# A change to a kernel

A Trainium2 kernel in Tile for eight cores. Each change is traced through the code before it is run; then its result is given, and at the end why.

## The reference

~~~python
import numpy as np
import jax
import jax.numpy as jnp
def _softmax(x, axis=-1):
    return jax.nn.softmax(x, axis=axis)
def _gelu(x):
    return jax.nn.gelu(x, approximate=True)
def _silu(x):
    return jax.nn.silu(x)
def _sigmoid(x):
    return jax.nn.sigmoid(x)
def _layernorm(x, axis=-1, eps=1e-05):
    m = jnp.mean(x, axis=axis, keepdims=True)
    v = jnp.var(x, axis=axis, keepdims=True)
    return (x - m) / jnp.sqrt(v + eps)
def _scatter_add(tgt, idx, src, axis=0):
    return tgt.at[idx].add(src)
def _segment_sum(src, seg, n):
    return jax.ops.segment_sum(src, seg, n)
kernel_name = 'mk_xattn_ffn_d1_seqx_r2_bac3b0'
def setup_float32(seed: int=0):
    np.random.seed(seed)
    _w = jnp.asarray
    def _rec_inputs():
        import jax
        import jax.numpy as jnp
        _rk = jax.random.key(0)
        x = -0.0002928 + 1 * jax.random.normal(jax.random.fold_in(_rk, 1), (8, 512, 512), jnp.float32)
        _lenS = 512 - jax.random.randint(jax.random.fold_in(_rk, 7), (8,), 0, max(1, 512 // 4) + 1, jnp.int32)
        _lenS2 = 512 - jax.random.randint(jax.random.fold_in(_rk, 8), (8,), 0, max(1, 512 // 4) + 1, jnp.int32)
        _ctx_1024P = jax.random.normal(jax.random.fold_in(_rk, 11), (8, 16, 512), jnp.float32)
        _ctx_1024c = jax.random.dirichlet(jax.random.fold_in(_rk, 511), 0.3 * jnp.ones((16,), jnp.float32), (8, 512))
        _ctx_1024t = jnp.einsum('bsk,bkd->bsd', _ctx_1024c, _ctx_1024P)
        _ctx_1024t = _ctx_1024t * jax.lax.rsqrt(jnp.mean(jnp.square(_ctx_1024t)) + 1e-12) * 0.953939
        ctx_1024 = -1.39393e-06 + 0.999914 * (_ctx_1024t + 0.3 * jax.random.normal(jax.random.fold_in(_rk, 611), (8, 512, 512), jnp.float32))
        return (x, ctx_1024)
    x, ctx_1024 = _rec_inputs()
    def _L0_xattn_setup():
        import jax, jax.numpy as jnp
        import numpy as np
        B, T, N_EMBD, N_HEAD = (2, 1024, 512, 16)
        HEAD = N_EMBD // N_HEAD
        WINDOW = 64
        key = jax.random.key(0)
        kq, kk, kv, kw = jax.random.split(key, 4)
        q = jax.random.normal(kq, (B, T, N_EMBD), dtype=jnp.float32)
        k = jax.random.normal(kk, (B, T, N_EMBD), dtype=jnp.float32)
        v = jax.random.normal(kv, (B, T, N_EMBD), dtype=jnp.float32)
        W_proj = jax.random.normal(kw, (N_EMBD, N_EMBD), dtype=jnp.float32) * (1.0 / np.sqrt(N_EMBD))
        b_proj = jnp.zeros((N_EMBD,), dtype=jnp.float32)
        return {'q': q, 'k': k, 'v': v, 'W_proj': W_proj, 'b_proj': b_proj}
    _L0_xattn_all = _L0_xattn_setup()
    _L0_xattn_in = {k: v for k, v in _L0_xattn_all.items() if k in ('W_proj', 'b_proj')}
    del _L0_xattn_all
    def _L0_ffn_setup():
        import jax, jax.numpy as jnp
        import numpy as np
        from jax import lax
        T, B, I, M, O = (128, 64, 512, 512, 512)
        def _xavier(key, shape):
            fan_out, fan_in = shape
            limit = float(np.sqrt(6.0 / (fan_in + fan_out)))
            return jax.random.uniform(key, shape, jnp.float32, -limit, limit)
        key = jax.random.key(0)
        ks = jax.random.split(key, 9)
        x = jax.random.normal(ks[0], (T, B, I), jnp.float32)
        return {'x': x, 'wf': _xavier(ks[1], (M, I)), 'uf': _xavier(ks[2], (M, M)), 'bf': jnp.zeros((M,), jnp.float32), 'wi': _xavier(ks[3], (M, I)), 'ui': _xavier(ks[4], (M, M)), 'bi': jnp.zeros((M,), jnp.float32), 'wc': _xavier(ks[5], (M, I)), 'uc': _xavier(ks[6], (M, M)), 'bc': jnp.zeros((M,), jnp.float32), 'wo': _xavier(ks[7], (O, I)), 'uo': _xavier(ks[8], (O, M)), 'bo': jnp.zeros((O,), jnp.float32), 'in_c': jnp.zeros((M,), jnp.float32)}
    _L0_ffn_all = _L0_ffn_setup()
    _L0_ffn_in = {k: v for k, v in _L0_ffn_all.items() if k in ('wf', 'uf', 'bf', 'wi', 'ui', 'bi', 'wc', 'uc', 'bc', 'wo', 'uo', 'bo', 'in_c')}
    del _L0_ffn_all
    return {'x': x, 'ctx_1024': ctx_1024, 'L0_xattn_W_proj': _L0_xattn_in['W_proj'], 'L0_xattn_b_proj': _L0_xattn_in['b_proj'], 'L0_ffn_wf': _L0_ffn_in['wf'], 'L0_ffn_uf': _L0_ffn_in['uf'], 'L0_ffn_bf': _L0_ffn_in['bf'], 'L0_ffn_wi': _L0_ffn_in['wi'], 'L0_ffn_ui': _L0_ffn_in['ui'], 'L0_ffn_bi': _L0_ffn_in['bi'], 'L0_ffn_wc': _L0_ffn_in['wc'], 'L0_ffn_uc': _L0_ffn_in['uc'], 'L0_ffn_bc': _L0_ffn_in['bc'], 'L0_ffn_wo': _L0_ffn_in['wo'], 'L0_ffn_uo': _L0_ffn_in['uo'], 'L0_ffn_bo': _L0_ffn_in['bo'], 'L0_ffn_in_c': _L0_ffn_in['in_c']}
def reference_float32(x, ctx_1024, L0_xattn_W_proj, L0_xattn_b_proj, L0_ffn_wf, L0_ffn_uf, L0_ffn_bf, L0_ffn_wi, L0_ffn_ui, L0_ffn_bi, L0_ffn_wc, L0_ffn_uc, L0_ffn_bc, L0_ffn_wo, L0_ffn_uo, L0_ffn_bo, L0_ffn_in_c):
    import jax
    import jax.numpy as jnp
    def _L0_xattn_ref(q, k, v, W_proj, b_proj):
        import jax, jax.numpy as jnp
        import numpy as np
        B, T, N_EMBD, N_HEAD = (2, 1024, 512, 16)
        HEAD = N_EMBD // N_HEAD
        WINDOW = 64
        Bsz, Tlen, _ = q.shape
        qh = q.reshape(Bsz, Tlen, N_HEAD, HEAD).transpose(0, 2, 1, 3)
        kh = k.reshape(Bsz, Tlen, N_HEAD, HEAD).transpose(0, 2, 1, 3)
        vh = v.reshape(Bsz, Tlen, N_HEAD, HEAD).transpose(0, 2, 1, 3)
        scale = 1.0 / np.sqrt(HEAD)
        scores = jnp.einsum('bhqd,bhkd->bhqk', qh, kh) * scale
        idx = jnp.arange(Tlen)
        dist = jnp.abs(idx[None, :] - idx[:, None])
        scores = jnp.where(dist[None, None] > WINDOW, -jnp.inf, scores)
        attn = jax.nn.softmax(scores, axis=-1)
        y = jnp.einsum('bhqk,bhkd->bhqd', attn, vh)
        y = y.transpose(0, 2, 1, 3).reshape(Bsz, Tlen, N_EMBD)
        return y @ W_proj.T + b_proj
    def _L0_ffn_ref(x, wf, uf, bf, wi, ui, bi, wc, uc, bc, wo, uo, bo, in_c):
        import jax, jax.numpy as jnp
        import numpy as np
        from jax import lax
        T, B, I, M, O = (128, 64, 512, 512, 512)
        def _xavier(key, shape):
            fan_out, fan_in = shape
            limit = float(np.sqrt(6.0 / (fan_in + fan_out)))
            return jax.random.uniform(key, shape, jnp.float32, -limit, limit)
        batch = x.shape[1]
        c0 = jnp.broadcast_to(in_c, (batch, in_c.shape[0]))
        def step(c, xt):
            ft = jax.nn.sigmoid(xt @ wf.T + c @ uf.T + bf)
            it = jax.nn.sigmoid(xt @ wi.T + c @ ui.T + bi)
            gt = jnp.tanh(xt @ wc.T + c @ uc.T + bc)
            c = ft * c + it * gt
            return (c, None)
        c_final, _ = lax.scan(step, c0, x)
        h = jnp.tanh(jnp.einsum('tbi,oi->tbo', x, wo) + c_final @ uo.T + bo)
        return h
    x = x + _L0_xattn_ref(_layernorm(x, axis=-1), ctx_1024, ctx_1024, L0_xattn_W_proj, L0_xattn_b_proj)
    x = x + _L0_ffn_ref(_layernorm(x, axis=-1), L0_ffn_wf, L0_ffn_uf, L0_ffn_bf, L0_ffn_wi, L0_ffn_ui, L0_ffn_bi, L0_ffn_wc, L0_ffn_uc, L0_ffn_bc, L0_ffn_wo, L0_ffn_uo, L0_ffn_bo, L0_ffn_in_c)
    return x
_drawn_inputs = setup_float32
def setup_float32(seed=0):
    import zlib
    import numpy as np
    out = dict(_drawn_inputs(seed))
    spreads = {'L0_xattn_b_proj': (0.0, 0.1),
     'L0_ffn_bf': (0.0, 0.8),
     'L0_ffn_bi': (0.0, 0.783),
     'L0_ffn_bc': (0.0, 0.1),
     'L0_ffn_bo': (0.0, 0.1),
     'L0_ffn_in_c': (0.0, 0.8)}
    factors = {}
    for name, (base, spread) in spreads.items():
        noise = np.random.default_rng([zlib.crc32(name.encode()), seed]).standard_normal(out[name].shape)
        drawn = base * np.exp(spread * noise) if base else spread * noise
        out[name] = jnp.asarray(drawn.astype(out[name].dtype))
    for name, factor in factors.items():
        out[name] = (out[name] * factor).astype(out[name].dtype)
    return out
def setup_inputs():
    return {k: jnp.asarray(v).astype(jnp.bfloat16) for k, v in setup_float32(0).items()}
def reference(**inputs):
    out = reference_float32(**{k: v.astype(jnp.float32) for k, v in inputs.items()})
    return jax.tree.map(lambda v: v.astype(jnp.bfloat16), out)
~~~

## The kernel

This version passes the check below.

~~~python
import concourse.bass as bass
from concourse import mybir
from concourse.expressions import smax, smin
from concourse.replica_groups import get_cc_xor_peer_info
BF = mybir.dt.bfloat16
F32 = mybir.dt.float32
AF = mybir.ActivationFunctionType
ALU = mybir.AluOpType
AX = mybir.AxisListType
NEG = -1.0e30
SC = 32 ** -0.5
def input_shard_spec():
    return {"x": (None, ("core_a", "core_b", "hbm"), None)}
def kernel(tc, ins, outs):
    nc = tc.nc
    out = outs[0]
    x_in, ctx = ins["x"], ins["ctx_1024"]
    from contextlib import ExitStack
    with ExitStack() as es:
        P1 = es.enter_context(tc.tile_pool(name="p1", bufs=1))
        W2 = es.enter_context(tc.tile_pool(name="w2", bufs=2))
        W4 = es.enter_context(tc.tile_pool(name="w4", bufs=4))
        PS = es.enter_context(tc.tile_pool(name="ps", bufs=1, space=bass.MemoryType.PSUM))
        def psum(tag, bufs):
            return PS.tile([128, 512], F32, name=tag, tag=tag, bufs=bufs)
        pid = nc.sync.partition_id()
        vpid = nc.vector.partition_id()
        gpid = nc.gpsimd.partition_id()
        wtok = smin(smax(pid - 1, 0), 5) * 64
        gtok = smin(smax(gpid - 1, 0), 5) * 64
        moff = 128 - (smin(vpid, 1) + smax(vpid - 6, 0)) * 64
        order = es.enter_context(ExitStack())
        order.enter_context(tc.manual_schedule(engines={
            mybir.EngineType.PE, mybir.EngineType.Activation, mybir.EngineType.DVE, mybir.EngineType.Pool,
            mybir.EngineType.SP}))
        xs = P1.tile([128, 4, 512], BF, name="xs")
        kT = [P1.tile([128, 4, 192], BF, name=f"kT{b}") for b in range(8)]
        QA = [P1.tile([128, 2, 4, 2, 128], BF, name=f"QA{i}") for i in range(2)]
        vA = P1.tile([128, 8, 512], BF, name="vA")
        vB = P1.tile([128, 8, 4, 128], BF, name="vB")
        bpb = P1.tile([128, 512], BF, name="bpb")
        wpn = P1.tile([128, 4, 512], BF, name="wpn")
        wpp = P1.tile([128, 4, 4, 4, 32], BF, name="wpp")
        wpT = P1.tile([128, 4, 512], BF, name="wpT")
        qx = P1.tile([128, 4, 512], BF, name="qx")
        xT2 = P1.tile([128, 4, 4, 128], BF, name="xT2")
        x1b = P1.tile([128, 4, 512], BF, name="x1b")
        mhalf = P1.tile([128, 1], F32, name="mhalf")
        ident = P1.tile([128, 128], BF, name="ident")
        mt = P1.tile([128, 320], BF, name="mt")
        msk = P1.tile([128, 2, 192], BF, name="msk")
        b3 = P1.tile([128, 12], BF, name="b3")
        c0 = P1.tile([128, 4], BF, name="c0")
        bb = P1.tile([128, 12, 64], BF, name="bb")
        sA = [P1.tile([128, 4, 64], BF, name=f"s{i}") for i in range(2)]
        bo1 = P1.tile([1, 512], BF, name="bo1")
        bo2 = P1.tile([1, 512], BF, name="bo2")
        ones1 = P1.tile([1, 128], BF, name="ones1")
        every = P1.tile([128, 4, 7, 512], BF, name="every")
        warm = P1.tile([128, 1], F32, name="warm")
        def pbf(tag):
            return PS.tile([128, 1024], BF, name=tag, tag=tag, bufs=1)
        xsrc = x_in.rearrange("(bp b2) s d -> (b2 s) bp d", b2=2)
        def load_kT(b):
            nc.sync.dma_start_transpose(out=kT[b][:], in_=ctx[b, bass.ds(wtok, 192), :])
        def load_vb(eng, tok, b):
            for ty in range(2):
                eng.dma_start(
                    out=vB[ty * 64:ty * 64 + 64, b, :, ty * 64:ty * 64 + 64],
                    in_=ctx[b, bass.ds(tok + 128, 64), :].rearrange("k (g t d) -> k g t d", g=4, t=2)[:, :, ty, :])
        WT = {}
        def load_w(n):
            t = P1.tile([128, 4, 512], BF, name="T" + n)
            nc.sync.dma_start_transpose(out=t[:], in_=ins["L0_ffn_" + n][:, :])
            WT[n] = t
        def load_va(b0):
            nc.sync.dma_start(out=vA[:, b0:b0 + 2, :],
                              in_=ctx[b0:b0 + 2, bass.ds(wtok, 128), :].rearrange("b k d -> k b d"))
        nc.scalar.dma_start(out=xs[:, 0:1, :], in_=xsrc[:, 0:1, :])
        load_kT(0)
        load_va(0)
        load_vb(nc.sync, wtok, 0)
        load_kT(1)
        load_vb(nc.sync, wtok, 1)
        nc.sync.dma_start(out=wpn[:], in_=ins["L0_xattn_W_proj"][:, :].rearrange("(c p) f -> p c f", p=128))
        load_kT(2)
        load_va(2)
        load_kT(3)
        nc.sync.dma_start(out=bpb[:], in_=ins["L0_xattn_b_proj"][:].partition_broadcast(128))
        for n in ("wf", "wi", "wc"):
            load_w(n)
        with nc.allow_non_contiguous_dma("tiny bias loads"):
            for i, n in enumerate(("bf", "bi", "bc")):
                nc.sync.dma_start(out=b3[:, 4 * i:4 * i + 4], in_=ins["L0_ffn_" + n][:].rearrange("(c p) -> p c", p=128))
            nc.sync.dma_start(out=c0[:], in_=ins["L0_ffn_in_c"][:].rearrange("(c p) -> p c", p=128))
        nc.sync.dma_start(out=bo1[:], in_=ins["L0_ffn_bo"][:].unsqueeze(0))
        load_kT(4)
        load_va(4)
        for n in ("uf", "ui", "uc"):
            load_w(n)
        load_kT(5)
        load_kT(6)
        load_va(6)
        load_kT(7)
        load_w("wo")
        load_w("uo")
        nc.vector.memset(warm[:], 0.0)
        nc.scalar.activation(warm[:], warm[:], AF.Exp)
        nc.scalar.dma_start(out=xs[:, 1:4, :], in_=xsrc[:, 1:4, :])
        nc.vector.memset(mhalf[:], -0.5)
        nc.vector.memset(ones1[:], 1.0)
        nc.vector.memset(QA[0][:], 0.0)
        nc.vector.memset(QA[1][:], 0.0)
        nc.gpsimd.memset(ident[:], 1.0)
        nc.gpsimd.affine_select(out=ident[:], in_=ident[:], pattern=[[1, 128]], compare_op=ALU.is_equal,
                                fill=0.0, base=0, channel_multiplier=-1)
        def make_mask():
            nc.gpsimd.memset(mt[:], 0.0)
            for p0 in (0, 64):
                v = mt[p0:p0 + 64, :]
                nc.gpsimd.affine_select(out=v, in_=v, pattern=[[1, 320]], compare_op=ALU.is_ge, fill=NEG,
                                        base=-64, channel_multiplier=-1)
                nc.gpsimd.affine_select(out=v, in_=v, pattern=[[-1, 320]], compare_op=ALU.is_ge, fill=NEG,
                                        base=192, channel_multiplier=1)
        def ln_stats(src, mul, tag):
            st = W2.tile([128, 6], F32, name="st", tag="st" + tag)
            nc.vector.bn_stats(st[:], src)
            mv = W2.tile([128, 2], F32, name="mv", tag="mv" + tag)
            nc.vector.bn_aggr(mv[:], st[:])
            r = W2.tile([128, 2], F32, name="r", tag="r" + tag)
            nc.vector.tensor_scalar(r[:, 1:2], mv[:, 1:2], 1e-5, mul, op0=ALU.add, op1=ALU.mult)
            nc.gpsimd.tensor_tensor(out=r[:, 0:1], in0=r[:, 1:2], in1=mhalf[:], op=ALU.pow)
            return mv, r
        def ln1_norm(bp, mv, r, eng):
            eng.tensor_scalar(qx[:, bp, :], xs[:, bp, :], mv[:, 0:1], r[:, 0:1], op0=ALU.subtract, op1=ALU.mult)
        def make_q(bp):
            mi = pbf("mi")
            for h in range(4):
                nc.tensor.transpose(mi[:, h * 128:h * 128 + 128], qx[:, bp, h * 128:h * 128 + 128], ident[:])
            qT = W2.tile([128, 4, 2, 64], BF, name="qT", tag="qT")
            qf = qT[:].rearrange("p h b q -> p (h b q)")
            if bp:
                nc.scalar.copy(qf, mi[:, 0:512])
            else:
                nc.vector.tensor_copy(qf, mi[:, 0:512])
            for j in range(4):
                rows = slice(32 * j, 32 * j + 32)
                dst = QA[bp % 2][rows, j // 2, :, :, (j % 2) * 64:(j % 2) * 64 + 64]
                (nc.gpsimd if bp else nc.vector).tensor_copy(dst, qT[rows])
        live = {}
        def scores(u):
            b, g = u // 4, u % 4
            qa, b2 = QA[(b // 2) % 2], b % 2
            S = psum("S", 2)[:, 0:384].rearrange("p (t k) -> p t k", t=2)
            nc.tensor.matmul(S[:, 0], lhsT=qa[:, 0, g, b2, :], rhs=kT[b][:, g, :], start=True, stop=True)
            nc.tensor.matmul(S[:, 1, 0:64], lhsT=qa[:, 1, g, b2, :], rhs=kT[b][:, g, 128:192], start=True, stop=True)
            nc.tensor.matmul(S[:, 1, 64:192], lhsT=qa[:, 1, g, b2, :], rhs=kT[b][:, g, 0:128], start=True, stop=True)
            live[u] = {"S": S}
        def maxes(u):
            S = live[u].pop("S")
            nm = W4.tile([128, 2], F32, name="nm", tag="nm")
            E = W4.tile([128, 2, 192], F32, name="E", tag="E")
            for ty in range(2):
                nc.vector.tensor_tensor_reduce(out=E[:, ty], in0=S[:, ty], in1=msk[:, ty], scale=-1.0, scalar=3.0e38,
                                               op0=ALU.add, op1=ALU.min, accum_out=nm[:, ty:ty + 1])
            live[u].update(E=E, nm=nm)
        sums = {}
        def exps(u):
            b, g = u // 4, u % 4
            if g == 0:
                sums[b] = W2.tile([128, 8], F32, name="sm", tag="sm")
            E, nm = live[u].pop("E"), live[u].pop("nm")
            Pt = W4.tile([128, 384], BF, name="Pt", tag="Pt")
            for ty in range(2):
                nc.scalar.activation(Pt[:, ty * 192:ty * 192 + 192], E[:, ty], AF.Exp, scale=-1.0, bias=nm[:, ty:ty + 1],
                                     accum_out=sums[b][:, 2 * g + ty:2 * g + ty + 1])
            live[u]["P"] = Pt
        def flips(u):
            Pt = live[u].pop("P")
            pt = pbf("pt")
            live[u]["pt"] = pt
            for ci in range(3):
                nc.tensor.transpose(pt[:, ci * 128:ci * 128 + 128], Pt[:, ci * 128:ci * 128 + 128], ident[:])
        def flip_out(u):
            pT = W4.tile([128, 384], BF, name="pT", tag="pT")
            if u % 4 == 1:
                nc.vector.tensor_copy(pT[:], live[u].pop("pt")[:, 0:384])
            else:
                nc.scalar.copy(pT[:], live[u].pop("pt")[:, 0:384])
            live[u]["pT"] = pT
        avs = {}
        def values(u):
            b, g = u // 4, u % 4
            if g == 0:
                avs[b] = psum("av", 2)
            pT = live[u].pop("pT")
            o = avs[b][:, g * 128:g * 128 + 128]
            nc.tensor.matmul(o, lhsT=pT[:, 128:256], rhs=vB[:, b, g, :], start=True, stop=False, skip_group_check=True)
            for ty in range(2):
                hp = 2 * g + ty
                nc.tensor.matmul(o[:, ty * 64:ty * 64 + 64], lhsT=pT[:, ty * 256:ty * 256 + 128],
                                 rhs=vA[:, b, hp * 64:hp * 64 + 64], start=False, stop=True, skip_group_check=True)
        Ys, yTs, x1s = {}, {}, {}
        def normalize(b):
            rc = W2.tile([128, 8], F32, name="rc", tag="rc")
            nc.vector.reciprocal(rc[:], sums.pop(b)[:])
            Y = W2.tile([128, 8, 32], BF, name="Y", tag="Y")
            avv = avs.pop(b)[:].rearrange("p (h t d) -> p h t d", h=8, t=2)
            for par in range(2):
                rows = slice(64 * par, 64 * par + 64)
                nc.vector.tensor_tensor(out=Y[rows], in0=avv[rows, :, par, :],
                                        in1=rc[rows].unsqueeze(2).broadcast_to([64, 8, 32]), op=ALU.mult)
            Ys[b] = Y
        def flip_y(b):
            Y, b2, bp = Ys.pop(b), b % 2, b // 2
            if b2 == 0:
                yTs[bp] = W2.tile([128, 4, 2, 64], BF, name="yT", tag="yT")
            mi_ps = pbf("mi")
            for j in range(2):
                nc.tensor.transpose(mi_ps[:, j * 128:j * 128 + 128],
                                    Y[:, 4 * j:4 * j + 4, :].rearrange("p h d -> p (h d)"), ident[:])
            nc.vector.tensor_copy(yTs[bp][:, :, b2, :], mi_ps[:, 0:256].rearrange("p (a q) -> p a q", q=64))
        xbs = {}
        def make_xb(bp):
            xb = W2.tile([128, 512], F32, name="xb", tag="xb")
            nc.gpsimd.tensor_tensor(out=xb[:], in0=xs[:, bp, :], in1=bpb[:], op=ALU.add)
            xbs[bp] = xb
        def proj(bp):
            yTp = yTs.pop(bp)
            pp = psum("av", 2)
            for jp in range(4):
                nc.tensor.matmul(pp[:], lhsT=yTp[:, jp].rearrange("p b q -> p (b q)"), rhs=wpT[:, jp, :],
                                 start=(jp == 0), stop=(jp == 3))
            x1 = W2.tile([128, 512], F32, name="x1", tag="x1")
            nc.vector.tensor_tensor(out=x1[:], in0=pp[:], in1=xbs.pop(bp)[:], op=ALU.add)
            mv, r = ln_stats(x1[:], 0.25, "b")
            xh = W2.tile([128, 512], BF, name="xh", tag="xh")
            nc.vector.tensor_scalar(xh[:], x1[:], mv[:, 0:1], r[:, 0:1], op0=ALU.subtract, op1=ALU.mult)
            nc.gpsimd.tensor_copy(x1b[:, bp, :], x1[:])
            x1s[bp] = xh
        def flip_x(bp):
            xh = x1s.pop(bp)
            mi_ps = pbf("mi")
            for k in range(4):
                nc.tensor.transpose(mi_ps[:, k * 128:k * 128 + 128], xh[:, k * 128:k * 128 + 128], ident[:])
            nc.scalar.copy(xT2[:, bp].rearrange("p k q -> p (k q)"), mi_ps[:, 0:512])
        def flip_wp(jp):
            mi_ps = pbf("mi")
            for c in range(4):
                nc.tensor.transpose(mi_ps[:, c * 128:c * 128 + 128], wpp[:, c, jp].rearrange("p h d -> p (h d)"), ident[:])
            nc.scalar.copy(wpT[:, jp, :], mi_ps[:, 0:512])
        fis, ggs = {}, {}
        bbf = bb[:].rearrange("p m q -> p (m q)")
        def open_fi(t):
            fis[t] = psum("fi", 1)
            nc.tensor.matmul(fis[t][:], lhsT=ident[:], rhs=bbf[:, 0:512], start=True, stop=False, skip_group_check=True)
        def open_g(t):
            ggs[t] = psum("gg", 1)[:, 0:256]
            nc.tensor.matmul(ggs[t], lhsT=ident[:], rhs=bbf[:, 512:768], start=True, stop=False, skip_group_check=True)
        def gate(n, dst, rhs_of, last):
            for m in range(4):
                for k in range(4):
                    nc.tensor.matmul(dst[:, m * 64:m * 64 + 64], lhsT=WT[n][:, k, m * 128:m * 128 + 128], rhs=rhs_of(k),
                                     start=False, stop=last and k == 3, skip_group_check=True)
        def of_x(t):
            return lambda k: xT2[:, t // 2, k, (t % 2) * 64:(t % 2) * 64 + 64]
        def of_s(t):
            return lambda k: sA[t % 2][:, k, :]
        acts = {}
        def tanh_fi(t):
            tfi = W2.tile([128, 512], BF, name="tfi", tag="tfi")
            nc.scalar.activation(tfi[:], fis.pop(t)[:], AF.Tanh, scale=0.25)
            a = W2.tile([128, 256], BF, name="a", tag="a")
            nc.vector.scalar_tensor_tensor(out=a[:], in0=tfi[:, 0:256], scalar=1.0,
                                           in1=sA[t % 2][:].rearrange("p k q -> p (k q)"), op0=ALU.add, op1=ALU.mult)
            acts[t] = (tfi, a)
        def tanh_g(t):
            tfi, a = acts.pop(t)
            tg = W2.tile([128, 256], BF, name="tg", tag="tg")
            nc.scalar.activation(tg[:], ggs.pop(t), AF.Tanh, scale=0.5)
            bq = W2.tile([128, 256], BF, name="bq", tag="bq")
            nc.vector.scalar_tensor_tensor(out=bq[:], in0=tfi[:, 256:512], scalar=1.0, in1=tg[:], op0=ALU.add, op1=ALU.mult)
            nc.vector.scalar_tensor_tensor(out=sA[(t + 1) % 2][:].rearrange("p k q -> p (k q)"), in0=a[:], scalar=0.5,
                                           in1=bq[:], op0=ALU.mult, op1=ALU.add)
        def w_fi(t):
            open_fi(t)
            gate("wf", fis[t][:, 0:256], of_x(t), False)
            gate("wi", fis[t][:, 256:512], of_x(t), False)
        def w_g(t):
            open_g(t)
            gate("wc", ggs[t], of_x(t), False)
        def u_fi(t):
            gate("uf", fis[t][:, 0:256], of_s(t), True)
            gate("ui", fis[t][:, 256:512], of_s(t), True)
        def u_g(t):
            gate("uc", ggs[t], of_s(t), True)
        lnr = {}
        lnr[0] = ln_stats(xs[:, 0, :], 32.0, "a")
        ln1_norm(0, *lnr[0], nc.vector)
        make_q(0)
        make_mask()
        nc.vector.tensor_copy(msk[:, 0, :], mt[:, bass.ds(moff, 192)])
        nc.vector.tensor_copy(msk[:, 1, 0:64], msk[:, 0, 128:192])
        nc.vector.tensor_copy(msk[:, 1, 64:192], msk[:, 0, 0:128])
        def const_vb(b0, nb):
            nc.gpsimd.memset(vB[0:64, b0:b0 + nb, :, 64:128], 0.0)
            nc.gpsimd.memset(vB[64:128, b0:b0 + nb, :, 0:64], 0.0)
        def use_bias():
            nc.vector.tensor_scalar(bb[:], b3[:].unsqueeze(2).broadcast_to([128, 12, 64]), 2.0, None, op0=ALU.mult)
            nc.vector.tensor_scalar(sA[0][:], c0[:].unsqueeze(2).broadcast_to([128, 4, 64]), 2.0, None, op0=ALU.mult)
            nc.vector.tensor_scalar(bo2[:], bo1[:], 2.0, None, op0=ALU.mult)
        def perm_wp(c):
            for j in range(2):
                nc.vector.tensor_copy(wpp[:, c, 2 * j:2 * j + 2],
                                      wpn[:, c, 256 * j:256 * j + 256].rearrange("p (h t d) -> p t h d", h=4, t=2))
        def load_v_rest():
            for b in range(2, 8):
                load_vb(nc.gpsimd, gtok, b)
        extra = {}
        def at(i, *f):
            extra.setdefault(i, []).extend(f)
        at(0, lambda: const_vb(0, 2))
        at(1, lambda: lnr.__setitem__(1, ln_stats(xs[:, 1, :], 32.0, "a")), lambda: ln1_norm(1, *lnr[1], nc.vector),
           lambda: const_vb(2, 6))
        at(2, lambda: make_q(1))
        at(4, lambda: load_v_rest())
        for c in range(4):
            at(4 + c, lambda c=c: perm_wp(c))
        for jp in range(4):
            at(8 + jp, lambda jp=jp: flip_wp(jp))
        at(8, lambda: make_xb(0))
        at(13, lambda: use_bias())
        for bp in range(4):
            o = 8 * bp
            if bp in (1, 2):
                at(o + 0, lambda bp=bp: lnr.__setitem__(bp + 1, ln_stats(xs[:, bp + 1, :], 32.0, "a")),
                   lambda bp=bp: ln1_norm(bp + 1, *lnr[bp + 1], nc.vector))
                at(o + 2, lambda bp=bp: make_q(bp + 1))
            if bp:
                at(o + 8, lambda bp=bp: make_xb(bp))
            at(o + 6, lambda bp=bp: normalize(2 * bp))
            at(o + 7, lambda bp=bp: flip_y(2 * bp))
            at(o + 10, lambda bp=bp: normalize(2 * bp + 1))
            at(o + 11, lambda bp=bp: flip_y(2 * bp + 1))
            at(o + 12, lambda bp=bp: proj(bp))
            if bp < 3:
                at(o + 14, lambda bp=bp: flip_x(bp))
                for j in range(2):
                    t, q = 2 * bp + j, o + 15 + 4 * j
                    at(q, lambda t=t: w_fi(t))
                    at(q + 1, lambda t=t: w_g(t))
                    at(q + 2, lambda t=t: u_fi(t), lambda t=t: tanh_fi(t))
                    at(q + 3, lambda t=t: u_g(t), lambda t=t: tanh_g(t))
        last = max(extra) + 1
        for i in range(last):
            if i < 32:
                scores(i)
            if 0 <= i - 3 < 32:
                values(i - 3)
            if 0 <= i - 2 < 32:
                flips(i - 2)
            if 0 <= i - 1 < 32:
                exps(i - 1)
            if i < 32:
                maxes(i)
            if 0 <= i - 2 < 32:
                flip_out(i - 2)
            for f in extra.get(i, []):
                f()
        flip_x(3)
        w_fi(6)
        w_g(6)
        u_fi(6)
        tanh_fi(6)
        u_g(6)
        tanh_g(6)
        w_fi(7)
        w_g(7)
        nc.vector.tensor_copy(every[0:1, 0, 0, 0:64], sA[1][0:1, 0, :])
        u_fi(7)
        tanh_fi(7)
        u_g(7)
        tanh_g(7)
        order.close()
        s = sA[0]
        sd = P1.tile([128, 4, 2, 64], BF, name="sd")
        nc.vector.tensor_copy(sd[:, :, 0, :], s[:])
        nc.scalar.copy(sd[:, :, 1, :], s[:])
        mine = [P1.tile([128, 512], BF, name=f"mine{i}") for i in range(4)]
        for bp in range(4):
            z = PS.tile([128, 512], F32, name="z", tag=("S", "S", "av", "av")[bp], bufs=2)
            nc.tensor.matmul(z[:], lhsT=ones1[:], rhs=bo2[:], start=True, stop=False)
            for k in range(4):
                nc.tensor.matmul(z[:], lhsT=xT2[:, bp, k, :], rhs=WT["wo"][:, k, :], start=False, stop=False)
            for k in range(4):
                nc.tensor.matmul(z[:], lhsT=sd[:, k].rearrange("p b q -> p (b q)"), rhs=WT["uo"][:, k, :],
                                 start=False, stop=(k == 3))
            h = W2.tile([128, 512], BF, name="h", tag="h")
            nc.scalar.activation(h[:], z[:], AF.Tanh, scale=0.5)
            nc.vector.tensor_tensor(out=mine[bp][:], in0=h[:], in1=x1b[:, bp, :], op=ALU.add)
        with tc.collective(replica_groups=[list(range(8))], shared_outs=[every[:]], sems=4) as cc:
            for arm in tc.SwitchCoreId([mybir.EngineType.Pool], n=256):
                rank = arm.logical % 8
                if rank == 0:
                    cc.wait_entry_barrier(synchronizes=[every[:]])
                    for bp in range(4):
                        inc = 0
                        for r in range(1, 8):
                            info = get_cc_xor_peer_info(arm.logical ^ r, r, node_id_4=arm.node_id_4)
                            inc += bin(info.peer_dma_mask).count("1")
                        cc.wait_inc(cc.sems[bp], inc, acquire=[every[:, bp]])
                else:
                    info = get_cc_xor_peer_info(arm.logical, rank, node_id_4=arm.node_id_4)
                    for bp in range(4):
                        cc.remote_dma(every[:, bp, rank - 1, :], mine[bp][:], remote_sem=cc.sems[bp],
                                      pid=info.peer_pid, routing_id=info.peer_routing_id,
                                      dma_engine_mask=info.peer_dma_mask)
        first = pid == 0
        for bp in range(4):
            for b2 in range(2):
                rows = slice(b2 * 64, b2 * 64 + 64)
                nc.sync.dma_start(out=out[2 * bp + b2, 0:64, :], in_=mine[bp][rows, :], cond=first)
                nc.sync.dma_start(out=out[2 * bp + b2, 64:512, :].rearrange("(r s) d -> s r d", r=7),
                                  in_=every[rows, bp], cond=first)
~~~

## The check

Each version is built for the chip and then run in the instruction-level simulator with its race detector on. The run must end, and the outputs must be finite and agree with the reference within bounds. A version can fail by a data race, a semaphore race, a deadlock, NaN or inf, wrong values, a read of memory that it has not written, or a refusal by the build. The simulator fills memory that was never written with NaN and refuses most reads of bytes that still belong to an earlier tile. Tile gives a tile its slot at its first write; tiles of one tag take their slots in the order in which the code first writes them, while other ready work may be reordered; a deadlock over slots is found when the kernel is built.

## Change 1, to the kernel above

~~~diff
--- before.py
+++ after.py
@@ -114,29 +114,31 @@
         nc.gpsimd.memset(ident[:], 1.0)
         nc.gpsimd.affine_select(out=ident[:], in_=ident[:], pattern=[[1, 128]], compare_op=ALU.is_equal,
                                 fill=0.0, base=0, channel_multiplier=-1)
-        def make_mask():
-            nc.gpsimd.memset(mt[:], 0.0)
-            for p0 in (0, 64):
-                v = mt[p0:p0 + 64, :]
-                nc.gpsimd.affine_select(out=v, in_=v, pattern=[[1, 320]], compare_op=ALU.is_ge, fill=NEG,
-                                        base=-64, channel_multiplier=-1)
-                nc.gpsimd.affine_select(out=v, in_=v, pattern=[[-1, 320]], compare_op=ALU.is_ge, fill=NEG,
-                                        base=192, channel_multiplier=1)
+        nc.gpsimd.memset(mt[:], 0.0)
+        for p0 in (0, 64):
+            v = mt[p0:p0 + 64, :]
+            nc.gpsimd.affine_select(out=v, in_=v, pattern=[[1, 320]], compare_op=ALU.is_ge, fill=NEG,
+                                    base=-64, channel_multiplier=-1)
+            nc.gpsimd.affine_select(out=v, in_=v, pattern=[[-1, 320]], compare_op=ALU.is_ge, fill=NEG,
+                                    base=192, channel_multiplier=1)
         def ln_stats(src, mul, tag):
-            st = W2.tile([128, 6], F32, name="st", tag="st" + tag)
+            st = W2.tile([128, 6], F32, name="st", tag="st" + tag, bufs=4)
             nc.vector.bn_stats(st[:], src)
-            mv = W2.tile([128, 2], F32, name="mv", tag="mv" + tag)
+            mv = W2.tile([128, 2], F32, name="mv", tag="mv" + tag, bufs=4)
             nc.vector.bn_aggr(mv[:], st[:])
-            r = W2.tile([128, 2], F32, name="r", tag="r" + tag)
+            r = W2.tile([128, 2], F32, name="r", tag="r" + tag, bufs=4)
             nc.vector.tensor_scalar(r[:, 1:2], mv[:, 1:2], 1e-5, mul, op0=ALU.add, op1=ALU.mult)
             nc.gpsimd.tensor_tensor(out=r[:, 0:1], in0=r[:, 1:2], in1=mhalf[:], op=ALU.pow)
             return mv, r
         def ln1_norm(bp, mv, r, eng):
             eng.tensor_scalar(qx[:, bp, :], xs[:, bp, :], mv[:, 0:1], r[:, 0:1], op0=ALU.subtract, op1=ALU.mult)
-        def make_q(bp):
-            mi = pbf("mi")
+        mis = {}
+        def q_flip(bp):
+            mi = mis["q"] = pbf("mi")
             for h in range(4):
                 nc.tensor.transpose(mi[:, h * 128:h * 128 + 128], qx[:, bp, h * 128:h * 128 + 128], ident[:])
+        def q_out(bp):
+            mi = mis.pop("q")
             qT = W2.tile([128, 4, 2, 64], BF, name="qT", tag="qT")
             qf = qT[:].rearrange("p h b q -> p (h b q)")
             if bp:
@@ -212,13 +214,16 @@
                                         in1=rc[rows].unsqueeze(2).broadcast_to([64, 8, 32]), op=ALU.mult)
             Ys[b] = Y
         def flip_y(b):
-            Y, b2, bp = Ys.pop(b), b % 2, b // 2
-            if b2 == 0:
-                yTs[bp] = W2.tile([128, 4, 2, 64], BF, name="yT", tag="yT")
-            mi_ps = pbf("mi")
+            Y = Ys.pop(b)
+            mi_ps = mis["y"] = pbf("mi")
             for j in range(2):
                 nc.tensor.transpose(mi_ps[:, j * 128:j * 128 + 128],
                                     Y[:, 4 * j:4 * j + 4, :].rearrange("p h d -> p (h d)"), ident[:])
+        def y_out(b):
+            b2, bp = b % 2, b // 2
+            mi_ps = mis.pop("y")
+            if b2 == 0:
+                yTs[bp] = W2.tile([128, 4, 2, 64], BF, name="yT", tag="yT")
             nc.vector.tensor_copy(yTs[bp][:, :, b2, :], mi_ps[:, 0:256].rearrange("p (a q) -> p a q", q=64))
         xbs = {}
         def make_xb(bp):
@@ -231,24 +236,31 @@
             for jp in range(4):
                 nc.tensor.matmul(pp[:], lhsT=yTp[:, jp].rearrange("p b q -> p (b q)"), rhs=wpT[:, jp, :],
                                  start=(jp == 0), stop=(jp == 3))
+            x1s[bp] = pp
+        def residual(bp):
+            pp = x1s.pop(bp)
             x1 = W2.tile([128, 512], F32, name="x1", tag="x1")
             nc.vector.tensor_tensor(out=x1[:], in0=pp[:], in1=xbs.pop(bp)[:], op=ALU.add)
-            mv, r = ln_stats(x1[:], 0.25, "b")
+            x1s[bp] = (x1,) + ln_stats(x1[:], 0.25, "b")
+            nc.gpsimd.tensor_copy(x1b[:, bp, :], x1[:])
+        def ln2_norm(bp):
+            x1, mv, r = x1s.pop(bp)
             xh = W2.tile([128, 512], BF, name="xh", tag="xh")
             nc.vector.tensor_scalar(xh[:], x1[:], mv[:, 0:1], r[:, 0:1], op0=ALU.subtract, op1=ALU.mult)
-            nc.gpsimd.tensor_copy(x1b[:, bp, :], x1[:])
             x1s[bp] = xh
         def flip_x(bp):
             xh = x1s.pop(bp)
-            mi_ps = pbf("mi")
+            mi_ps = mis["x"] = pbf("mi")
             for k in range(4):
                 nc.tensor.transpose(mi_ps[:, k * 128:k * 128 + 128], xh[:, k * 128:k * 128 + 128], ident[:])
-            nc.scalar.copy(xT2[:, bp].rearrange("p k q -> p (k q)"), mi_ps[:, 0:512])
+        def x_out(bp):
+            nc.scalar.copy(xT2[:, bp].rearrange("p k q -> p (k q)"), mis.pop("x")[:, 0:512])
         def flip_wp(jp):
-            mi_ps = pbf("mi")
+            mi_ps = mis["w"] = pbf("mi")
             for c in range(4):
                 nc.tensor.transpose(mi_ps[:, c * 128:c * 128 + 128], wpp[:, c, jp].rearrange("p h d -> p (h d)"), ident[:])
-            nc.scalar.copy(wpT[:, jp, :], mi_ps[:, 0:512])
+        def wp_out(jp):
+            nc.scalar.copy(wpT[:, jp, :], mis.pop("w")[:, 0:512])
         fis, ggs = {}, {}
         bbf = bb[:].rearrange("p m q -> p (m q)")
         def open_fi(t):
@@ -270,14 +282,18 @@
         def tanh_fi(t):
             tfi = W2.tile([128, 512], BF, name="tfi", tag="tfi")
             nc.scalar.activation(tfi[:], fis.pop(t)[:], AF.Tanh, scale=0.25)
+            acts[t] = tfi
+        def forget(t):
             a = W2.tile([128, 256], BF, name="a", tag="a")
-            nc.vector.scalar_tensor_tensor(out=a[:], in0=tfi[:, 0:256], scalar=1.0,
+            nc.vector.scalar_tensor_tensor(out=a[:], in0=acts[t][:, 0:256], scalar=1.0,
                                            in1=sA[t % 2][:].rearrange("p k q -> p (k q)"), op0=ALU.add, op1=ALU.mult)
-            acts[t] = (tfi, a)
+            acts[t] = (acts[t], a)
         def tanh_g(t):
-            tfi, a = acts.pop(t)
             tg = W2.tile([128, 256], BF, name="tg", tag="tg")
             nc.scalar.activation(tg[:], ggs.pop(t), AF.Tanh, scale=0.5)
+            acts[t] += (tg,)
+        def update(t):
+            tfi, a, tg = acts.pop(t)
             bq = W2.tile([128, 256], BF, name="bq", tag="bq")
             nc.vector.scalar_tensor_tensor(out=bq[:], in0=tfi[:, 256:512], scalar=1.0, in1=tg[:], op0=ALU.add, op1=ALU.mult)
             nc.vector.scalar_tensor_tensor(out=sA[(t + 1) % 2][:].rearrange("p k q -> p (k q)"), in0=a[:], scalar=0.5,
@@ -295,10 +311,15 @@
         def u_g(t):
             gate("uc", ggs[t], of_s(t), True)
         lnr = {}
-        lnr[0] = ln_stats(xs[:, 0, :], 32.0, "a")
-        ln1_norm(0, *lnr[0], nc.vector)
-        make_q(0)
-        make_mask()
+        def ln1_stats(bp):
+            lnr[bp] = ln_stats(xs[:, bp, :], 32.0, "a")
+        def ln1_out(bp):
+            ln1_norm(bp, *lnr[bp], nc.vector)
+        ln1_stats(0)
+        ln1_out(0)
+        q_flip(0)
+        ln1_stats(1)
+        q_out(0)
         nc.vector.tensor_copy(msk[:, 0, :], mt[:, bass.ds(moff, 192)])
         nc.vector.tensor_copy(msk[:, 1, 0:64], msk[:, 0, 128:192])
         nc.vector.tensor_copy(msk[:, 1, 64:192], msk[:, 0, 0:128])
@@ -316,71 +337,75 @@
         def load_v_rest():
             for b in range(2, 8):
                 load_vb(nc.gpsimd, gtok, b)
-        extra = {}
-        def at(i, *f):
-            extra.setdefault(i, []).extend(f)
-        at(0, lambda: const_vb(0, 2))
-        at(1, lambda: lnr.__setitem__(1, ln_stats(xs[:, 1, :], 32.0, "a")), lambda: ln1_norm(1, *lnr[1], nc.vector),
-           lambda: const_vb(2, 6))
-        at(2, lambda: make_q(1))
-        at(4, lambda: load_v_rest())
+        plan = {}
+        def at(i, where, f, *args):
+            plan.setdefault((i, where), []).append((f, args))
+        def run(i, where):
+            for f, args in plan.get((i, where), []):
+                f(*args)
+        at(0, "pool", const_vb, 0, 2)
+        at(0, "dve1", ln1_stats, 2)
+        at(1, "dve1", ln1_stats, 3)
+        at(1, "dve1", ln1_out, 1)
+        at(2, "pe1", q_flip, 1)
+        at(2, "act1", q_out, 1)
+        at(2, "pool", const_vb, 2, 6)
+        at(2, "dve1", ln1_out, 2)
+        at(3, "dve1", ln1_out, 3)
+        at(3, "pool", load_v_rest)
         for c in range(4):
-            at(4 + c, lambda c=c: perm_wp(c))
+            at(3 + c // 2, "dve1", perm_wp, c)
         for jp in range(4):
-            at(8 + jp, lambda jp=jp: flip_wp(jp))
-        at(8, lambda: make_xb(0))
-        at(13, lambda: use_bias())
+            at((5, 6, 8, 9)[jp], "pe1", flip_wp, jp)
+            at((5, 6, 8, 9)[jp], "act1", wp_out, jp)
+        at(12, "dve1", use_bias)
         for bp in range(4):
             o = 8 * bp
             if bp in (1, 2):
-                at(o + 0, lambda bp=bp: lnr.__setitem__(bp + 1, ln_stats(xs[:, bp + 1, :], 32.0, "a")),
-                   lambda bp=bp: ln1_norm(bp + 1, *lnr[bp + 1], nc.vector))
-                at(o + 2, lambda bp=bp: make_q(bp + 1))
-            if bp:
-                at(o + 8, lambda bp=bp: make_xb(bp))
-            at(o + 6, lambda bp=bp: normalize(2 * bp))
-            at(o + 7, lambda bp=bp: flip_y(2 * bp))
-            at(o + 10, lambda bp=bp: normalize(2 * bp + 1))
-            at(o + 11, lambda bp=bp: flip_y(2 * bp + 1))
-            at(o + 12, lambda bp=bp: proj(bp))
-            if bp < 3:
-                at(o + 14, lambda bp=bp: flip_x(bp))
-                for j in range(2):
-                    t, q = 2 * bp + j, o + 15 + 4 * j
-                    at(q, lambda t=t: w_fi(t))
-                    at(q + 1, lambda t=t: w_g(t))
-                    at(q + 2, lambda t=t: u_fi(t), lambda t=t: tanh_fi(t))
-                    at(q + 3, lambda t=t: u_g(t), lambda t=t: tanh_g(t))
-        last = max(extra) + 1
-        for i in range(last):
+                at(o + 2, "pe1", q_flip, bp + 1)
+                at(o + 2, "act1", q_out, bp + 1)
+            at(o + 7, "pool", make_xb, bp)
+            for b in (2 * bp, 2 * bp + 1):
+                at(4 * b + 6, "dve1", normalize, b)
+                at(4 * b + 7, "pe1", flip_y, b)
+                at(4 * b + 7, "dve1", y_out, b)
+            at(o + 12, "pe1", proj, bp)
+            at(o + 13, "dve0", residual, bp)
+            at(o + 14, "dve0", ln2_norm, bp)
+            at(o + 14, "pe2", flip_x, bp)
+            at(o + 14, "act1", x_out, bp)
+            for j in range(2):
+                t, q = 2 * bp + j, o + 15 + 4 * j
+                at(q, "pe1", w_fi, t)
+                at(q + 1, "pe1", w_g, t)
+                at(q + 2, "pe1", u_fi, t)
+                at(q + 3, "pe1", u_g, t)
+                at(q + 3, "act0", tanh_fi, t)
+                at(q + 3, "dve1", forget, t)
+                at(q + 4, "act0", tanh_g, t)
+                at(q + 4, "dve1", update, t)
+        at(43, "dve2", lambda: nc.vector.tensor_copy(every[0:1, 0, 0, 0:64], sA[1][0:1, 0, :]))
+        for i in range(48):
             if i < 32:
                 scores(i)
             if 0 <= i - 3 < 32:
                 values(i - 3)
             if 0 <= i - 2 < 32:
                 flips(i - 2)
+            run(i, "act0")
+            run(i, "pe1")
             if 0 <= i - 1 < 32:
                 exps(i - 1)
+            run(i, "dve0")
+            run(i, "pe2")
             if i < 32:
                 maxes(i)
             if 0 <= i - 2 < 32:
                 flip_out(i - 2)
-            for f in extra.get(i, []):
-                f()
-        flip_x(3)
-        w_fi(6)
-        w_g(6)
-        u_fi(6)
-        tanh_fi(6)
-        u_g(6)
-        tanh_g(6)
-        w_fi(7)
-        w_g(7)
-        nc.vector.tensor_copy(every[0:1, 0, 0, 0:64], sA[1][0:1, 0, :])
-        u_fi(7)
-        tanh_fi(7)
-        u_g(7)
-        tanh_g(7)
+            run(i, "act1")
+            run(i, "dve1")
+            run(i, "dve2")
+            run(i, "pool")
         order.close()
         s = sA[0]
         sd = P1.tile([128, 4, 2, 64], BF, name="sd")
@@ -417,8 +442,9 @@
                                       dma_engine_mask=info.peer_dma_mask)
         first = pid == 0
         for bp in range(4):
+            nc.sync.dma_start(out=out[2 * bp:2 * bp + 2, 0:64, :], in_=mine[bp][:], cond=first)
+        for bp in range(4):
             for b2 in range(2):
                 rows = slice(b2 * 64, b2 * 64 + 64)
-                nc.sync.dma_start(out=out[2 * bp + b2, 0:64, :], in_=mine[bp][rows, :], cond=first)
                 nc.sync.dma_start(out=out[2 * bp + b2, 64:512, :].rearrange("(r s) d -> s r d", r=7),
                                   in_=every[rows, bp], cond=first)
~~~

### Trace

1. The diff, hunk by hunk.
   - The `mt` mask code moves inline, ahead of `ln_stats`. The tags `st`, `mv` and `r` get `bufs=4`.
   - `make_q`, `flip_y`, `flip_x` and `flip_wp` each split into a PE half and an evacuating half. They are linked by `mis` on the one-slot PSUM tag `mi`.
   - `proj` splits into `proj`, `residual` and `ln2_norm`, linked by `x1s`.
   - The tanh steps split into `tanh_fi`, `forget`, `tanh_g` and `update`, linked by `acts`.
   - `extra` becomes `plan`, keyed by trip and place, in a loop of 48 trips that absorbs the old tail.
   - Four output DMAs of `[2,64,512]` from `mine[bp]` `[128,512]` replace eight of `[64,512]`.

2. Mask and statistics. Pool order is now `ident`, `mt`, then the first `pow`. The DVE copies from `mt` into `msk` still follow in the code, so `mt` is written before `mt[:, bass.ds(moff, 192)]` is read. `ln1_stats` runs for bp 0 and 1 before the loop, for 2 at trip 0 and for 3 at trip 1. Four `mv` and `r` tiles can be alive together, and `bufs=4` gives each its own slot. Growth per partition is a few small slots.

3. Is `qx` ready, and is `QA` overwritten too early? `ln1_out` runs at trips 1, 2 and 3 in "dve1"; `q_flip` runs at 2, 10 and 18. Every `qx` block is written before its transpose. `q_out(2)` at trip 10 writes `QA[0]`, last read by `scores(7)` at trip 7 and next by `scores(16)`. `q_out(3)` at 18 writes `QA[1]`, last read by `scores(15)`. `q_out(1)` at 2 precedes `scores(8)`. No overwrite precedes a needed read.

4. Can `mi` deadlock with one slot under a fixed engine order? Its users by trip are:
   - q at 2, 10, 18;
   - wp at 5, 6, 8, 9;
   - y at 7, 11, 15, 19, 23, 27, 31, 35;
   - x at 14, 22, 30, 38.

   No trip appears twice, and each evacuation comes later in the same trip, in "act1" or "dve1". The slot is therefore always released by an instruction traced before the next flip. Pre-loop `q_flip(0)` is drained by `q_out(0)` before the loop.

5. Projection inputs. `perm_wp` runs c=0,1 at trip 3 and c=2,3 at trip 4. `flip_wp(0)` at 5 reads all four `c`, already written. The last `wp_out` is at 9, and `proj(0)` is at 12. `flip_y(1)` and `y_out(1)` are at 11, after `normalize(1)` at 10, whose last `values(7)` is earlier in that trip. At bp=3, `normalize(7)` is at 34, `y_out(7)` at 35 and `proj(3)` at 36. The inputs arrive in order.

6. Does holding `pp` a trip longer block the two `av` slots? First writes come as av0 at 3, av1 at 7, av2 at 11, pp0 at 12, av3 at 15, av4 at 19, pp1 at 20. Releases are av0 at 6, av1 at 10, pp0 at 13, av2 at 14, av3 at 18. Av2 takes av0's slot and pp0 takes av1's. Av3 at 15 finds both released, and pp1 at 20 finds av3 released. At the end, av7 is written at 31, released at 34, and pp3 comes at 36. No cycle forms.

7. Residual chain. `make_xb(bp)` at 8bp+7 precedes `residual` at 8bp+13. `x1s[bp]` holds `pp`, then `(x1, mv, r)`, then `xh`, and each pop matches its form. `ln2_norm` is in "dve0" of 8bp+14, `flip_x` in "pe2" of that trip after it, and `x_out` in "act1". `w_fi(2bp)` at 8bp+15 finds `xT2[:, bp]` written.

8. The recurrence: q is 15+4t. For t=0: `w_fi` 15, `w_g` 16, `u_fi` 17, then at 18 `tanh_fi` in "act0", `u_g` in "pe1" and `forget` in "dve1"; at 19 `tanh_g`, then `update`. `w_fi(1)` at 19 reuses the `fi` bank after `tanh_fi(0)` at 18. `w_g(1)` at 20 follows `tanh_g(0)`. `u_fi(1)` at 21 follows `update(0)`, which wrote `sA[1]`. A middle trip, t=3, has q=27 and `update` at 31, against `u_fi(4)` at 33. For t=7: q=43, `u_g` at 46, `tanh_g` and `update` at 47, the last trip of `range(48)`. `acts[t]` goes from a tile to a pair to a triple, and `update` unpacks three. `use_bias` at 12 fills `bb` and `sA[0]` before 15.

9. PSUM accumulation and banks. `open_fi` and `open_g` remain the only `start=True` in their banks, followed by gates with `start=False`. The Trainium skill's PSUM page says a `first_mm` clears the bits of the whole bank for the quadrants written. Other transposes use `mi` or `pt`, different banks. Tanh reads are ordered after the accumulating gates by tile dependencies, so engines do not meet in one bank.

10. Is a planned function never run, or is `every` touched differently? The places used are act0, pe1, dve0, pe2, act1, dve1, dve2 and pool; all eight have a `run`. The latest entries are at 47. The `every` write at 43 in "dve2" follows `update(6)` in "dve1" and reads `sA[1]`. The collective still follows with its entry barrier on `every`.

11. V loads. `const_vb(0, 2)` at trip 0 precedes `values(0)` at 3. `const_vb(2, 6)` at 2 and `load_v_rest` at 3 precede `values(8)` at 11. The memsets and DMAs fill complementary diagonal blocks, so nothing read is left unwritten.

12. Does the new output DMA misplace rows? Destination `out[2bp:2bp+2, 0:64, :]` runs over b2, s, d: 2·64·512 = 65536 elements. Source partition b2·64+s runs in the same order, also 65536. `xsrc` loaded rows as `(b2 s)`, so row 64 of `mine` belongs to batch 2bp+1, position 0. The DRAM pattern is three-dimensional and the SBUF pattern two-dimensional, with partitions in dim 0 as required. The skill's DMA page picks k from both slowest dims; 2 and 128 give k=2, a matter of speed. Whether the builder demands equal shapes is not printed; no shown line refuses it. The regions do not overlap the `64:512` writes.

13. Weighing. Every moved producer precedes its readers, and every slot is released in the code before its reuse. The riskiest new access is the unequal-rank output DMA; matching element order and count close it for values, leaving a small chance of refusal. The forecast is that the version passes.

Verdict before the run: it passes the check (chance of passing: 77 in 100).

### Result

The version passed the check.

## Why change 1 passed

A near version produced NaN or inf:

~~~text
concourse.bass_interp.WorkerFailure: Worker process crashed during simulation: 1 (exit code 1), 2 (exit code 1), 3 (exit code 1), 4 (exit code 1), 5 (exit code 1), 6 (exit code 1), 7 (exit code 1), 8 (exit code 1)
Worker 1 raised bass_rust.NonfiniteError: mi_376 has 32768 nan elements, 50%
(The other workers' errors are in this exception's `raised`, and on stderr.)
~~~

From that version to this one:

~~~diff
--- before.py
+++ after.py
@@ -355,5 +355,5 @@
         at(3, "pool", load_v_rest)
         for c in range(4):
-            at(4 + c // 2, "dve1", perm_wp, c)
+            at(3 + c // 2, "dve1", perm_wp, c)
         for jp in range(4):
             at((5, 6, 8, 9)[jp], "pe1", flip_wp, jp)
~~~

The near version broke in the trips given to the projection-weight path. `perm_wp(c)` fills `wpp[:, c, ...]`, one `c` per call. `flip_wp(jp)` transposes `wpp[:, c, jp]` for all four `c`. So the first `flip_wp`, at trip 5 in "pe1", needs every `perm_wp` traced before it.

The line that secures this is `at(3 + c // 2, "dve1", perm_wp, c)`: c=0,1 run at trip 3 and c=2,3 at trip 4, both before trip 5.

The near version had `4 + c // 2`, so c=2,3 were traced in "dve1" of trip 5. In the loop, `run(i, "pe1")` comes before `run(i, "dve1")`. The transposes therefore read `wpp[:, 2, 0]` and `wpp[:, 3, 0]` before anything had written them, and Tile makes no wait for a write traced later.

The message fits. `mi` is `[128, 1024]`, and `flip_wp` writes 512 columns. Two of four blocks unwritten give 128 × 256 = 32768 NaN elements, which is 50% of the 128 × 512 written. The message does not name the call, but the two versions differ in that one line only, and `flip_wp(0)` is the only flip that the line puts ahead of its inputs: `flip_wp(1)` comes at trip 6.

The rule comes from the code's trace order, together with the simulator's NaN fill of unwritten memory.

On a chip. No chip run of this version is shown, and a pass in the simulator leaves that open.

The trace in hindsight. The forecast was right. Step 5 decided it: "runs c=0,1 at trip 3 and c=2,3 at trip 4", set against `flip_wp(0)` at 5 reading all four `c`. The near version moved exactly that margin.

Step 2 is false in one place: "Four `mv` and `r` tiles can be alive together". `ln1_out(0)` makes the last read of the first pair before `ln1_stats(1)` writes the second, so at most three are alive, at trip 1 between `ln1_stats(3)` and `ln1_out(1)`. The forecast does not turn on it, since `bufs=4` covers three. Step 6, recounted, holds.

Step 12 left open whether the builder accepts a `[2, 64, 512]` destination against a `[128, 512]` source; the pass settles that it does, and that the values land correctly in the simulator.

To carry over. When a kernel's steps are split into per-engine places inside a trip, compare the producer's trip and place with the first reader's: a producer in a later place of the same trip is traced after the read, and the read does not wait for it.
